# A change to a kernel

A Trainium2 kernel in raw Bass. Each change is traced through the code before it is run; then its result is given, and at the end why.

## The inputs

From the reference program:

~~~python
kernel_name = 'mk_perceiver_d1_seqx_r8_22f2fb'
~~~

The reference program's inputs, by name, type and shape:

~~~text
x: float32 [4, 128, 128]
ctx_1024: float32 [4, 2048, 128]
mask_Bx1xSxS2_if1: int32 [4, 1, 128, 2048]
L0_xattn_Wq: float32 [128, 128]
L0_xattn_bq: float32 [128]
L0_xattn_Wk: float32 [128, 128]
L0_xattn_bk: float32 [128]
L0_xattn_Wv: float32 [128, 128]
L0_xattn_bv: float32 [128]
L0_xattn_Wo: float32 [128, 128]
L0_xattn_bo: float32 [128]
L0_attn_wq: float32 [128, 128]
L0_attn_bq: float32 [128]
L0_attn_wk: float32 [128, 128]
L0_attn_bk: float32 [128]
L0_attn_wv: float32 [128, 128]
L0_attn_bv: float32 [128]
L0_ffn_W_exp: float32 [128, 512]
L0_ffn_b_exp: float32 [512]
L0_ffn_up_weights: float32 [9, 256, 2, 2]
L0_ffn_up_bias: float32 [512]
L0_ffn_down_weights: float32 [9, 256, 2, 2]
L0_ffn_W_con: float32 [512, 128]
L0_ffn_b_con: float32 [128]
L0_ffn_down_bias: float32 [128]
~~~

## The kernel

This version passes the check below. Parts that the changes do not touch are left out, as marked.

~~~python
from contextlib import ExitStack
import concourse.bass as bass
from concourse import mybir
F32 = mybir.dt.float32
BF16 = mybir.dt.bfloat16
I32 = mybir.dt.int32
ALU = mybir.AluOpType
ACT = mybir.ActivationFunctionType
# ... lines 9 to 19 stand in the diff
    KEYS = ctxT_in.shape[2]
    H, DK = 16, 8
    KT = KEYS // 128
    PAIRS = H // 2
    QUADS = H // 4
    G = B * QUADS
    CHUNKS = KEYS // 512
    WAVES = G * CHUNKS
    HID = w_exp.shape[1]
    HB = HID // 128
    STAGES = w_up.shape[0]
    VT = 3
    assert S == 128 and D == 128 and CHUNKS == 4 and HB == 4
    with ExitStack() as es:
        def sb(name, shape, dt=F32):
            return es.enter_context(nc.sbuf_tensor(name, shape, dt))
        def psum(name, shape):
            return es.enter_context(nc.psum_tensor(name, shape, F32))
        def sem(name):
            return es.enter_context(nc.semaphore(name))
# ... lines 40 to 50 left out
        ident = sb("ident", [128, 128])
# ... lines 52 to 59 left out
        ctxT = sb("ctxT", [128, 2, KEYS])
        kparts = sb("kparts", [128, 3, KEYS], BF16)
        krest = sb("krest", [128, 2, 512])
        kstack = sb("kstack", [128, 2, PAIRS, KEYS], BF16)
        qstack = sb("qstack", [128, PAIRS, B * S], BF16)
# ... lines 65 to 112 left out
        mask_sb = kstack[:, 0, :, :].rearrange("p a k -> p (a k)").bitcast(I32).rearrange("p (b k) -> p b k", b=B)
        g_mem = kstack[:].rearrange("p a b k -> p (a b k)").bitcast(F32)
        g_kT, g_keep, g_drop, g_s, g_pT, g_v, g_mask = (g_mem[:, KEYS * i:KEYS * i + KEYS] for i in range(7))
        g_q, g_qh, g_heads, g_negmax, g_sum = (g_mem[:, a:b] for a, b in (
# ... lines 117 to 121 left out
        in_x, in_x1, in_wq, in_wk, in_wv, in_rows, in_tail = map(sem, ("in_x", "in_x1", "in_wq", "in_wk", "in_wv", "in_rows", "in_tail"))
        in_ctx = [[sem(f"in_ctx{i}{c}") for c in range(CHUNKS)] for i in range(2)]
        in_block, in_ffn, in_row, row_out = sem("in_block"), sem("in_ffn"), sem("in_row"), sem("row_out")
        in_stage = [sem("in_stage0"), sem("in_stage1")]
        q_out = [sem("q_out0"), sem("q_out1")]
        q_in = [sem("q_in0"), sem("q_in1")]
        q_in_first = sem("q_in_first")
        k_out = [sem(f"k_out{c}") for c in range(CHUNKS)]
# ... lines 130 to 136 stand in the diff
        act = sem("act_chain")
        stage_done = sem("stage_done")
        consts = sem("consts")
        var_ready, rstd_ready, xn_ready, xnT_ps, xnT_ready, q_ps, qf_ready, q_split = map(
            sem, ("var_ready", "rstd_ready", "xn_ready", "xnT_ps", "xnT_ready", "q_ps", "qf_ready", "q_split"))
        k_ps, k1_ready, krest_ready, k2_ready, k3_ready, v_ps, v_ready, vt_ones = map(
            sem, ("k_ps", "k1_ready", "krest_ready", "k2_ready", "k3_ready", "v_ps", "v_ready", "vt_ones"))
        a_ps, a_max, pv_done = map(sem, ("a_ps", "a_max", "pv_done"))
        b_ps = [sem("b_ps0"), sem("b_ps1")]
        p_ready = [sem("p_ready0"), sem("p_ready1")]
        negmax_ready, mparts_ready, m_ps, m_ready = map(sem, ("negmax_ready", "mparts_ready", "m_ps", "m_ready"))
        oT_ready, o_ps, osum_ready, att_ready = map(sem, ("oT_ready", "o_ps", "osum_ready", "att_ready"))
        tail_ps, tail_sb, t_var, t_rs, x1v_ready, xo_ready, t_xn_ready, s_max_ready = map(
            sem, ("tail_ps", "tail_sb", "t_var", "t_rs", "x1v_ready", "xo_ready", "t_xn_ready", "s_max_ready"))
        up_b_ready, down_ready, out_bias_ready, up_ps, gelu_ready, dn_tps, w_dn_ready, dn_ps, y_ready = map(
            sem, ("up_b_ready", "down_ready", "out_bias_ready", "up_ps", "gelu_ready", "dn_tps", "w_dn_ready", "dn_ps", "y_ready"))
        mask_in = sem("mask_in")
        mask_read, low_ready, low_ps, low_read, flag_ready = map(
            sem, ("mask_read", "low_ready", "low_ps", "low_read", "flag_ready"))
        q_saved, g_in_q, g_in_mask, g_mask_read, g_k_ready, g_qh_ready, g_s_ps, g_max_ready, g_p_ready = map(
            sem, ("q_saved", "g_in_q", "g_in_mask", "g_mask_read", "g_k_ready", "g_qh_ready", "g_s_ps", "g_max_ready", "g_p_ready"))
        g_pT_ps, g_pT_ready, g_o_ps, g_o_read, g_dve = map(
            sem, ("g_pT_ps", "g_pT_ready", "g_o_ps", "g_o_read", "g_dve"))
        def chain_of(eng, s):
            n = [0]
            def link(ins, wait=True):
                n[0] += 1
                ins.then_inc(s, 1)
                if wait:
                    eng.wait_ge(s, n[0])
            return link
# ... lines 168 to 179 left out
        def shared_task(n, place):
            b, at = divmod(n, CHUNKS * QUADS)
# ... lines 182 to 217 left out
        bank_of, before, last = {}, {}, {}
        free_at = [0, 0, 0, 0]
        def give(task, bank, at):
# ... lines 221 to 224 left out
            free_at[bank] = at + turns(task)
# ... lines 226 to 230 left out
        at = 0
        for n in range(WAVES):
            for e in range(2):
                for task in (("key", n, e, 1), ("key", n, e, 0), shared_task(n, e)):
                    if task:
                        give(task, min(range(4), key=lambda i: free_at[i]), at)
                        at += 1
        for task in [("out", G - 1, "out", 0)] + [("tail", B - 1, what, 0) for what in TAIL]:
            give(task, 2, at)
        G_PREP = [("k", c) for c in range(CHUNKS)] + [("v", c) for c in range(CHUNKS)]
        general = [t for b in range(B, 2 * B) for t in [("prep", b) + p for p in G_PREP] + [("tail", b, what, 0) for what in TAIL]]
        before[general[0]] = (y_ready, B)
# ... lines 243 to 249 stand in the diff
        WARM, FILL, KEEP = 24, 28, 12
        UP_BANK = (ps_c[:, 0, :], ps_c[:, 1, :], ps_c[:, 2, :], ps_a[:, 3, :])
        DOWN_BANK = (ps_a[:, 0, :], ps_a[:, 1, :], ps_o[:], ps_m)
# ... lines 253 to 255 left out
        PIECES = [("blocks", 0)] + [("stage", n) for n in range(STAGES)] + [("row", 0)] + [("stage", n) for n in range(STAGES, 2 * STAGES)]
# ... lines 257 to 261 left out
        pieces_of[-1] = pieces_of[-1] + PIECES[at_piece:]
        def masked(eng):
# ... lines 264 to 284 stand in the diff
            part = Q_PART[s0]
            eng.wait_ge(q_split, 3 * i + part + 1)
            eng.dma_start(q_scratch[DK * s0:DK * (s0 + n), :, sl].rearrange("(s d) h c -> (d h) s c", s=n),
                          qparts[:, part:part + 1, sl].broadcast_to([128, n, S * (b1 - b0)])).then_inc(q_out[i], 16)
        def get_q(eng, i, heads, p0, p1, done):
            b0, b1 = PHASES[i]
            sl = slice(S * b0, S * b1)
            eng.wait_ge(zeros_ready[i], 1)
# ... lines 293 to 299 stand in the diff
                if b >= 2:
                    sp.wait_ge(v_ps, CHUNKS * (b - 2) + c + 1)
                    sp.wait_ge(k_ps, CHUNKS * (b - 2) + c + 1)
                sl = slice(512 * c, 512 * c + 512)
                sp.dma_start(ctxT[:, b % 2, sl], ctxT_in[b % B, :, sl]).then_inc(in_ctx[b % 2][c], 16)
            sp.dma_start(x_sb[:, 0, :], x[0]).then_inc(in_x, 16)
            load_ctx(0, 0)
            sp.dma_start(x_sb[:, 1:B, :], x[1:B].rearrange("b s d -> s b d")).then_inc(in_x1, 16)
            sp.dma_start(wq_sb[:], w_q).then_inc(in_wq, 16)
# ... lines 309 to 347 stand in the diff
                load_ctx(2, c)
            sp.dma_start(rows[:].rearrange("p r d -> p (r d)"), bias_rows.partition_broadcast(128)).then_inc(in_rows, 16)
# ... lines 350 to 375 stand in the diff
                for z in range(QUADS):
# ... lines 377 to 384 stand in the diff
                sp.dma_start(mask_sb[:, m, :], mask[m, 0]).then_inc(mask_in, 16)
            def store(turn):
                for b in range(B):
                    sp.wait_ge(y_ready, B * turn + b + 1)
                    sp.dma_start(out[b], y_sb[:, b, :]).then_inc(y_out, 16)
# ... lines 390 to 396 stand in the diff
                    if b >= 1:
                        sp.wait_ge(g_mask_read, b)
# ... lines 399 to 403 left out
        def _(gp):
            link = chain_of(gp, pool)
            link(nc.gpsimd.memset(ident[:], 0.0))
            link(nc.gpsimd.affine_select(out=ident[:], in_=ident[:], compare_op=ALU.not_equal, fill=1.0, base=0,
                                         pattern=[[-1, 128]], channel_multiplier=1))
# ... lines 409 to 415 stand in the diff
                sl = slice(512 * c, 512 * c + 512)
                nc.gpsimd.tensor_copy(kparts[:, 1, sl], krest[:, c % 2, :]).then_inc(k2_ready, 1)
            def split_third(b, c):
                n = CHUNKS * b + c
                gp.wait_ge(k2_ready, n + 1)
                sl = slice(512 * c, 512 * c + 512)
                nc.gpsimd.tensor_tensor(kparts[:, 0, sl], krest[:, c % 2, :], kparts[:, 1, sl],
                                        ALU.subtract).then_inc(k3_ready, 1)
            def split_max(g):
# ... lines 425 to 428 left out
                part = mparts[:, i, :, :].rearrange("q e (h c) -> q e h c", h=2)
                if g == 0:
                    gp.wait_ge(consts, 3)
                link(nc.gpsimd.tensor_copy(part[:, :, :, MAX_ROW], negmax[:, i, :, :]))
                link(nc.gpsimd.tensor_tensor(mrest[:, i, :, :], negmax[:, i, :, :], part[:, :, :, MAX_ROW], ALU.subtract))
                link(nc.gpsimd.tensor_copy(part[:, :, :, MAX_ROW + 1], mrest[:, i, :, :]))
                nc.gpsimd.tensor_tensor(part[:, :, :, MAX_ROW + 2], mrest[:, i, :, :], part[:, :, :, MAX_ROW + 1],
# ... lines 436 to 439 left out
            def add_value_bias(b):
                gp.wait_ge(in_rows, 16)
                nc.gpsimd.tensor_tensor(x1v[:], x1[:], rows[:, 1, :], ALU.add).then_inc(x1v_ready, 1)
            def load_stage(n):
                src = w_up[n] if n < STAGES else w_down[2 * STAGES - 1 - n]
                gp.dma_start(stage_w[:, n % 2, :], src.partition_broadcast(128)).then_inc(in_stage[n % 2], 16)
            def butterfly(s, by_row, y, turn, weights, done=None):
                weights = weights.rearrange("p (n s i j) -> p n i j s", s=s, i=2, j=2)
                parts, _, size = y.shape
                yr = y[:, turn % 2, :].rearrange("p (n i s) -> p n i s", i=2, s=s)
                shape = [parts, size // (2 * s), 2, s]
                first, second = (yr[:, :, e:e + 1, :].broadcast_to(shape) for e in range(2))
# ... lines 452 to 454 left out
                link(nc.gpsimd.tensor_tensor(va, w0, first, ALU.mult), wait=False)
                link(nc.gpsimd.tensor_tensor(vb, w1, second, ALU.mult))
                added = nc.gpsimd.tensor_tensor(y[:, (turn + 1) % 2, :], a, b, ALU.add)
                if done is None:
                    link(added)
                else:
                    added.then_inc(done, 1)
                    if turn + 2 < 2 * STAGES:
                        load_stage(turn + 2)
            def piece(what, n):
# ... lines 465 to 471 left out
                elif what == "row":
# ... lines 473 to 477 left out
                    for i in range(HB):
                        link(nc.gpsimd.tensor_copy(up_bcol[BLOCK * i:BLOCK * i + BLOCK, :],
                                                   row_y[:, (STAGES - INNER) % 2, :].rearrange("c (j k) -> c k j", k=4)[:, i, :]))
                    nc.gpsimd.tensor_tensor(up_bcol[:], up_bcol[:], ub_col[:], ALU.add).then_inc(up_b_ready, 1)
# ... lines 482 to 494 left out
            def split_q(i):
                sl = slice(S * PHASES[i][0], S * PHASES[i][1])
                gp.wait_ge(qf_ready, i + 1)
                nc.gpsimd.tensor_copy(qparts[:, 0, sl], qf[:, sl]).then_inc(q_split, 1)
                gp.wait_ge(q_split, 3 * i + 1)
                link(nc.gpsimd.tensor_tensor(qrest[:, sl], qf[:, sl], qparts[:, 0, sl], ALU.subtract))
                nc.gpsimd.tensor_copy(qparts[:, 1, sl], qrest[:, sl]).then_inc(q_split, 1)
                gp.wait_ge(q_split, 3 * i + 2)
                nc.gpsimd.tensor_tensor(qparts[:, 2, sl], qrest[:, sl], qparts[:, 1, sl], ALU.subtract).then_inc(q_split, 1)
# ... lines 504 to 508 left out
                split_third(0, c)
            nc.gpsimd.memset(mparts[:], 0.0).then_inc(consts, 1)
# ... lines 511 to 517 stand in the diff
            for c in range(CHUNKS - 1):
                split_second(1, c)
                split_third(1, c)
            K_AT = {wave // CHUNKS: task for (wave, place), task in PREP_AT.items() if task[2] == "k"}
            for g in range(G):
                b, z = divmod(g, QUADS)
# ... lines 524 to 533 left out
                if g == 0:
                    load_stage(0)
                    load_stage(1)
                    for i in range(1, QUADS):
# ... lines 538 to 540 left out
                if g == 2:
# ... lines 542 to 544 left out
                    nc.gpsimd.tensor_tensor(xo_sb[:], x_sb[:], rows[:, 0:1, :].broadcast_to([128, B, D]), ALU.add).then_inc(xo_ready, 1)
                    nc.gpsimd.tensor_tensor(out_bias[:], rows[:, 2, :], rows[:, 3, :], ALU.add).then_inc(out_bias_ready, 1)
# ... lines 547 to 555 left out
        def _(act_e):
            link = chain_of(act_e, act)
            def take(task, src):
                kind, b, what, c = task
                n = CHUNKS * b + c
                sl = slice(512 * c, 512 * c + 512)
                if what == "max":
                    act_e.wait_ge(m_ps, b + 1)
                    g_b, z = divmod(b, QUADS)
                    for h in range(2):
                        at = 64 * h + MAX_ROW
                        nc.scalar.copy(qstack[at:at + MROWS, 2 * z:2 * z + 2, S * g_b:S * g_b + S],
                                       src[at:at + MROWS, 0:128].bitcast(BF16).rearrange("m (e s) -> m e s", e=2)).then_inc(m_ready, 1)
                elif what == "k" and b >= B:
                    act_e.wait_ge(k_ps, n + 1)
                    nc.scalar.activation(g_kT[:, sl], src, ACT.Identity, bias=cols[:, 1:2]).then_inc(g_k_ready, 1)
                elif what == "v" and b >= B:
                    act_e.wait_ge(v_ps, n + 1)
                    nc.scalar.copy(g_v[:, sl], src).then_inc(v_ready, 1)
                elif what == "k":
                    act_e.wait_ge(k_ps, n + 1)
# ... lines 577 to 583 stand in the diff
                    if b >= VT:
                        act_e.wait_ge(pv_done, CHUNKS * QUADS * (b - VT + 1))
                    nc.scalar.copy(vt[:, b % VT, 4 * c:4 * c + 4, :, 0:DK],
                                   src.rearrange("p (t h d) -> p t h d", t=4, h=H)).then_inc(v_ready, 1)
                elif kind == "tail":
                    if what in ("project", "self_out"):
                        return
                    act_e.wait_ge(tail_ps, len(TAIL) * b + TAIL.index(what) + 1)
                    if what == "turn_att":
                        nc.scalar.activation(attT[:], src[:, 0:S], ACT.Identity, bias=cols[:, 2:3]).then_inc(tail_sb, 1)
                    elif what == "turn_x1":
                        nc.scalar.copy(t_xnT[:], src[:, 0:S]).then_inc(tail_sb, 1)
                    elif what == "qkv":
                        link(nc.scalar.activation(s_qT[:], src[:, 0:S], ACT.Identity, bias=abq_s[:], scale=float(D) ** -0.5), wait=False)
                        link(nc.scalar.activation(s_kT[:], src[:, S:2 * S], ACT.Identity, bias=cols[:, 4:5]), wait=False)
                        nc.scalar.copy(s_v[:], src[:, 2 * S:2 * S + D]).then_inc(tail_sb, 1)
                    elif what == "scores":
                        act_e.wait_ge(s_max_ready, b + 1)
                        nc.scalar.activation(s_p[:], src[:, 0:S], ACT.Exp, bias=s_negmax[:],
                                             accum_out=s_sum[:]).then_inc(tail_sb, 1)
                    elif what == "turn_p":
                        nc.scalar.copy(s_pT[:], src[:, 0:S]).then_inc(tail_sb, 1)
                    elif what == "turn_x2":
                        nc.scalar.copy(f_xnT[:, S * (b % B):S * (b % B) + S], src[:, 0:S]).then_inc(tail_sb, 1)
            def exp_half(n, e, h):
                act_e.wait_ge(b_ps[h], 2 * n + e + 1)
                if n >= 2 and (e, h) == (0, 1):
                    act_e.wait_ge(pv_done, n - 1)
                nc.scalar.activation(probs[:, n % 2, e, h, :], ring(("key", n, e, h)), ACT.Exp).then_inc(p_ready[h], 1)
            def take_outputs(g):
                act_e.wait_ge(pv_done, CHUNKS * (g + 1))
                if g >= 2:
                    act_e.wait_ge(o_ps, g - 1)
                nc.scalar.copy(oT[:, g % 2, :], ps_o[:, 0:S]).then_inc(oT_ready, 1)
            def take_xn(i):
                b0, b1 = PHASES[i]
                act_e.wait_ge(xnT_ps, i + 1)
                nc.scalar.copy(xnT[:, S * b0:S * b1], ps_o[:, S * b0:S * b1]).then_inc(xnT_ready, 1)
            act_e.dma_start(wk_sb[:], w_k).then_inc(in_wk, 16)
            act_e.dma_start(cols[:], bias_cols).then_inc(in_wk, 16)
            act_e.wait_ge(consts, 2)
# ... lines 625 to 649 stand in the diff
            take(("prep", 1, "k", 0), K1_BANK)
            for n in range(WAVES):
                g, c = divmod(n, CHUNKS)
# ... lines 653 to 670 left out
            def hidden(turn, i, j0, j1):
                b0, b1 = FFN_PHASES[i]
                sl = slice(S * b0, S * b1)
                act_e.wait_ge(up_b_ready, 1)
                for j in range(j0, j1):
                    act_e.wait_ge(up_ps, HB * (2 * turn + i) + j + 1)
                    nc.scalar.activation(f_h[:, j, sl], UP_BANK[j][:, sl], ACT.Gelu,
# ... lines 678 to 691 left out
            with masked(act_e):
                act_e.wait_ge(y_out, 16 * B)
                for b in range(B):
                    for what, c in G_PREP:
                        take(("prep", B + b, what, c), ps_m)
                    with act_e.Fori(0, H) as h:
                        n = h + H * b + 1
                        act_e.wait_ge(g_max_ready, n)
                        nc.scalar.activation(g_s, g_s, ACT.Exp, bias=g_negmax, accum_out=g_sum).then_inc(g_p_ready, 1)
                        act_e.wait_ge(g_pT_ps, n)
# ... lines 702 to 708 left out
        def _(ve):
            link = chain_of(ve, dve)
            def split_rest(b, c, src):
                n = CHUNKS * b + c
                sl = slice(512 * c, 512 * c + 512)
                ve.wait_ge(k1_ready, n + 1)
                if n >= 2:
                    ve.wait_ge(k3_ready, n - 1)
                nc.vector.scalar_tensor_tensor(out=krest[:, c % 2, :], in0=src, scalar=cols[:, 1:2],
                                               in1=kparts[:, 2, sl], op0=ALU.add, op1=ALU.subtract).then_inc(krest_ready, 1)
            def split_second(c):
                ve.wait_ge(krest_ready, c + 1)
                nc.vector.tensor_copy(kparts[:, 1, 512 * c:512 * c + 512], krest[:, c % 2, :]).then_inc(k2_ready, 1)
            def wave_max(m, e):
                g, c = divmod(m, CHUNKS)
                for h in range(2):
                    n = 4 * m + 2 * e + h
                    ve.wait_ge(a_ps, n + 1)
                    nc.vector.tensor_reduce(smax[:, g % 2, e, h, c:c + 1], ps_c[:, n % 3, :], AX.X, ALU.max).then_inc(a_max, 1)
# ... lines 728 to 733 left out
            def take_sums(g):
                ve.wait_ge(o_ps, g + 1)
                b, z = divmod(g, QUADS)
                src = ring(("out", g, "out", 0))[:, 0:128].rearrange("q (j d) -> q j d", j=4)[:, :, 0:DK + 1]
                nc.vector.tensor_copy(osum[:, b % 2, 4 * z:4 * z + 4, :], src).then_inc(osum_ready, 1)
            def normalise(b):
                if b < B:
                    ve.wait_ge(osum_ready, QUADS * (b + 1))
# ... lines 742 to 748 left out
            def take(task, src):
# ... lines 750 to 760 left out
                if what == "project":
# ... lines 762 to 765 left out
                    nc.vector.tensor_tensor(x1[:], src[:, 0:D], xo_sb[:, b % B, :], ALU.add).then_inc(tail_sb, 1)
                    ve.wait_ge(tail_sb, len(TAIL) * b + TAIL.index(what) + 1)
                    tail_stats(x1[:])
                elif what == "scores":
                    nc.vector.tensor_reduce(s_negmax[:], src[:, 0:S], AX.X, ALU.max, negate=True).then_inc(s_max_ready, 1)
                elif what == "self_out":
                    nc.vector.scalar_tensor_tensor(out=x2[:, b % B, :], in0=src[:, 0:D], scalar=s_rsum[:], in1=x1v[:],
                                                   op0=ALU.mult, op1=ALU.add).then_inc(tail_sb, 1)
# ... lines 774 to 783 left out
            def search_mask(b):
                ve.wait_ge(mask_in, 16 * B)
                nc.vector.tensor_reduce(mask_min[:, b:b + 1], mask_sb[:, b, :], AX.X, ALU.min,
                                        apply_absolute_value=True).then_inc(mask_read, 1)
            def lowest_mask():
                ve.wait_ge(mask_read, B)
                nc.vector.tensor_reduce(mask_low[:], mask_min[:], AX.X, ALU.min).then_inc(low_ready, 1)
            def set_flag():
                ve.wait_ge(low_ps, 1)
                nc.vector.tensor_reduce(flag_f[:], ps_o[0:1, 0:128], AX.X, ALU.min).then_inc(low_read, 1)
                ve.wait_ge(low_read, 1)
                nc.vector.tensor_scalar(flag[:], flag_f[:], 0.0, None, ALU.is_equal).then_inc(flag_ready, 1)
            def take_q(i):
                sl = slice(S * PHASES[i][0], S * PHASES[i][1])
                ve.wait_ge(q_ps, i + 1)
                nc.vector.tensor_scalar(qf[:, sl], ps_m[:, sl], cols[:, 0:1], float(DK) ** -0.5, ALU.add, ALU.mult).then_inc(qf_ready, 1)
            def split_q(i):
                sl = slice(S * PHASES[i][0], S * PHASES[i][1])
                ve.wait_ge(qf_ready, i + 1)
                nc.vector.tensor_copy(qparts[:, 0, sl], qf[:, sl]).then_inc(q_split, 1)
                ve.wait_ge(q_split, 3 * i + 1)
                link(nc.vector.tensor_tensor(qrest[:, sl], qf[:, sl], qparts[:, 0, sl], ALU.subtract))
                nc.vector.tensor_copy(qparts[:, 1, sl], qrest[:, sl]).then_inc(q_split, 1)
                ve.wait_ge(q_split, 3 * i + 2)
                nc.vector.tensor_tensor(qparts[:, 2, sl], qrest[:, sl], qparts[:, 1, sl], ALU.subtract).then_inc(q_split, 1)
            def stats_x(i):
                b0, b1 = PHASES[i]
                ve.wait_ge((in_x, in_x1)[i], 16)
                for b in range(b0, b1):
                    link(nc.vector.bn_stats(stats[:, b, :], x_sb[:, b, :]), wait=(b == b1 - 1))
                for b in range(b0, b1):
                    link(nc.vector.bn_aggr(moments[:, b, :], stats[:, b, :]), wait=(b == b1 - 1))
                nc.vector.tensor_scalar_add(moments[:, b0:b1, 1], moments[:, b0:b1, 1], EPS).then_inc(var_ready, 1)
            def norm_x(i):
                b0, b1 = PHASES[i]
                ve.wait_ge(rstd_ready, i + 1)
                for b in range(b0, b1):
# ... lines 821 to 827 stand in the diff
            ve.wait_ge(in_wk, 32)
            split_rest(0, 0, K_BANK[0])
            split_second(0)
# ... lines 831 to 844 left out
            for n in range(WAVES):
                g, c = divmod(n, CHUNKS)
                b, z = divmod(g, QUADS)
# ... lines 848 to 853 left out
                if between and between[0] == "out":
                    take_sums(between[1])
                    if between[1] % QUADS == QUADS - 1:
                        normalise(between[1] // QUADS)
# ... lines 858 to 879 left out
            def add_bias(b0, b1):
                link(nc.vector.tensor_tensor(x2b[:, b0:b1, :], x2[:, b0:b1, :],
                                             out_bias[:].unsqueeze(1).broadcast_to([128, b1 - b0, D]), ALU.add))
            def result(turn, b):
                ve.wait_ge(dn_ps, B * turn + b + 1)
                nc.vector.tensor_tensor(y_sb[:, b, :], DOWN_BANK[b][:, 0:D], x2b[:, b, :], ALU.add).then_inc(y_ready, 1)
# ... lines 886 to 899 left out
                for b in range(B):
                    result(turn, b)
# ... lines 902 to 908 stand in the diff
                    nc.vector.tensor_scalar(g_drop, g_mask.bitcast(I32), 0.0, None, ALU.is_equal).then_inc(g_mask_read, 1)
                    ve.wait_ge(g_mask_read, b + 1)
                    link(nc.vector.tensor_scalar(g_keep, g_drop, -1.0, 1.0, ALU.mult, ALU.add))
                    LINKS = 2 * CHUNKS
                    with ve.Fori(0, H) as h:
                        n = h + H * b + 1
                        nc.vector.tensor_scalar(g_qh, g_q[:, S * b:S * b + S], g_heads[:, bass.ds(h, 1)], None,
                                                ALU.mult).then_inc(g_qh_ready, 1)
                        ve.wait_ge(g_s_ps, n)
                        for c in range(CHUNKS):
                            sl = slice(512 * c, 512 * c + 512)
                            nc.vector.tensor_tensor(g_s[:, sl], g_bank(c), g_keep[:, sl], ALU.mult).then_inc(g_dve, 1)
                            ve.wait_ge(g_dve, (n - 1) * LINKS + 2 * c + 1)
                            nc.vector.scalar_tensor_tensor(out=g_s[:, sl], in0=g_drop[:, sl], scalar=-1e9, in1=g_s[:, sl],
                                                           op0=ALU.mult, op1=ALU.add).then_inc(g_dve, 1)
                        ve.wait_ge(g_dve, n * LINKS)
                        nc.vector.tensor_reduce(g_negmax, g_s, AX.X, ALU.max, negate=True).then_inc(g_max_ready, 1)
                        ve.wait_ge(g_o_ps, n)
                        sums = osum[:, b % 2, :, :]
                        nc.vector.tensor_copy(sums[:, bass.ds(h, 1), 0:DK], ps_m[:, 0:DK].unsqueeze(1)).then_inc(g_o_read, 1)
                        nc.vector.tensor_copy(sums[:, bass.ds(h, 1), DK:DK + 1], g_sum.unsqueeze(1)).then_inc(g_o_read, 1)
                    ve.wait_ge(g_o_read, 2 * H * (b + 1))
# ... lines 931 to 935 left out
        def _(pe):
            def put(task, dst):
                kind, b, what, c = task
                n = CHUNKS * b + c
                if what == "out":
                    pe.wait_ge(oT_ready, b + 1)
                    nc.tensor.transpose(dst[:, 0:128], oT[:, b % 2, :], ident[:]).then_inc(o_ps, 1)
                elif what == "max":
                    pe.wait_ge(mparts_ready, b + 1)
                    for e in range(2):
                        ins = nc.tensor.transpose(dst[:, 64 * e:64 * e + 64].bitcast(BF16), mparts[:, b % 2, e, :], identb[:])
                    ins.then_inc(m_ps, 1)
                elif what == "down":
                    pe.wait_ge(stage_done, 2 * STAGES)
                    for j in range(HB):
                        ins = nc.tensor.transpose(dst[:, 128 * j:128 * j + 128], down_y[:, 0, 128 * j:128 * j + 128], ident[:])
                    ins.then_inc(dn_tps, 1)
                elif what == "k":
                    pe.wait_ge(in_ctx[b % 2][c], 16 * (b // 2 + 1))
                    pe.wait_ge(in_wk, 32)
                    nc.tensor.matmul(dst, wk_sb[:], ctxT[:, b % 2, 512 * c:512 * c + 512], start=True, stop=True).then_inc(k_ps, 1)
                elif what == "v":
                    pe.wait_ge(in_ctx[b % 2][c], 16 * (b // 2 + 1))
                    pe.wait_ge(in_wv, 16)
                    for t in range(4):
                        key = 512 * c + 128 * t
                        ins = nc.tensor.matmul(dst[:, 128 * t:128 * t + 128], ctxT[:, b % 2, key:key + 128], wv_sb[:],
                                               start=True, stop=True)
                    ins.then_inc(v_ps, 1)
                elif what == "turn_att":
                    pe.wait_ge(att_ready, b + 1)
                    nc.tensor.transpose(dst[:, 0:S], att[:], ident[:]).then_inc(tail_ps, 1)
                elif what == "project":
                    pe.wait_ge(in_tail, 64)
                    nc.tensor.matmul(dst[:, 0:D], attT[:], wo_sb[:], start=True, stop=True).then_inc(tail_ps, 1)
                elif what in ("turn_x1", "turn_x2"):
                    pe.wait_ge(t_xn_ready, 2 * b + 1 + (what == "turn_x2"))
                    nc.tensor.transpose(dst[:, 0:S], t_xn[:], ident[:]).then_inc(tail_ps, 1)
                elif what == "qkv":
                    nc.tensor.matmul(dst[:, 0:S], aq_sb[:], t_xnT[:], start=True, stop=True)
                    nc.tensor.matmul(dst[:, S:2 * S], ak_sb[:], t_xnT[:], start=True, stop=True)
                    nc.tensor.matmul(dst[:, 2 * S:2 * S + D], t_xnT[:], av_sb[:], start=True, stop=True).then_inc(tail_ps, 1)
                elif what == "scores":
                    nc.tensor.matmul(dst[:, 0:S], s_qT[:], s_kT[:], start=True, stop=True).then_inc(tail_ps, 1)
                elif what == "turn_p":
                    nc.tensor.transpose(dst[:, 0:S], s_p[:], ident[:]).then_inc(tail_ps, 1)
                elif what == "self_out":
                    nc.tensor.matmul(dst[:, 0:D], s_pT[:], s_v[:], start=True, stop=True).then_inc(tail_ps, 1)
            def put_shared(task, dst=ps_m):
# ... lines 985 to 987 left out
                put(task, dst)
            def by_query(m, e, h):
                g, c = divmod(m, CHUNKS)
                b, z = divmod(g, QUADS)
                p = 2 * z + e
# ... lines 993 to 1010 stand in the diff
                g, c = divmod(n, CHUNKS)
                b, z = divmod(g, QUADS)
                p = 2 * z + e
                if c == 0:
# ... lines 1015 to 1021 stand in the diff
                                           qstack[at, p, S * b:S * b + S], start=True, stop=True)
                ins.then_inc(b_ps[h], 1)
            def pair_by_key(n, e):
                g, c = divmod(n, CHUNKS)
                b, z = divmod(g, QUADS)
                if c == 0 and e == 0:
                    pe.wait_ge(m_ready, 2 * (g + 1))
                for h in (1, 0):
                    pe.wait_ge(*before["key", n, e, h])
# ... lines 1031 to 1037 stand in the diff
                            ins.then_inc(b_ps[h], 1)
            def outputs(n):
                g, c = divmod(n, CHUNKS)
                b, z = divmod(g, QUADS)
# ... lines 1042 to 1050 left out
                for t in range(4):
                    for e in range(2):
                        for h in range(2):
                            j = 2 * e + h
                            ins = nc.tensor.matmul(ps_o[32 * j:32 * j + DK + 1, 0:S], vt[:, b % VT, 4 * c + t, 4 * z + j, :],
# ... lines 1056 to 1058 left out
            def turn_xn(i):
                for b in range(*PHASES[i]):
                    pe.wait_ge(xn_ready, b + 1)
                    ins = nc.tensor.transpose(ps_o[:, S * b:S * b + S], xn[:, b, :], ident[:])
                ins.then_inc(xnT_ps, 1)
            def project_q(i):
                sl = slice(S * PHASES[i][0], S * PHASES[i][1])
                pe.wait_ge(xnT_ready, i + 1)
                nc.tensor.matmul(ps_m[:, sl], wq_sb[:], xnT[:, sl], start=True, stop=True).then_inc(q_ps, 1)
            def keep_clock(n, dst):
                for i in range(n):
                    nc.tensor.transpose(dst.bitcast(BF16), identb[:], identb[:])
# ... lines 1071 to 1142 left out
            def last_tail(turn):
# ... lines 1144 to 1147 left out
                for what in TAIL:
# ... lines 1149 to 1153 left out
                    elif what == "turn_x1":
                        if turn == 0:
                            pe.wait_ge(low_ready, 1)
                            nc.tensor.transpose(ps_o[0:1, 0:128], mask_low[:], ident[:]).then_inc(low_ps, 1)
# ... lines 1158 to 1169 left out
            with masked(pe):
                for b in range(B):
# ... lines 1172 to 1175 left out
                    with pe.Fori(0, H) as h:
                        n = h + H * b + 1
# ... lines 1178 to 1182 left out
                        for t in range(KT):
                            ins = nc.tensor.transpose(g_bank(t // 4)[:, 128 * (t % 4):128 * (t % 4) + 128],
                                                      g_s[:, 128 * t:128 * t + 128], ident[:])
                        ins.then_inc(g_pT_ps, 1)
                        pe.wait_ge(g_pT_ready, n)
                        for t in range(KT):
                            ins = nc.tensor.matmul(ps_m[:, 0:DK], g_pT[:, 128 * t:128 * t + 128],
                                                   g_v[:, bass.ds(h * DK + D * t, DK)], start=(t == 0), stop=(t == KT - 1))
                        ins.then_inc(g_o_ps, 1)
                    pe.wait_ge(g_o_read, 2 * H * (b + 1))
# ... lines 1193 to 1195 left out
def kernel(**inputs):
    import numpy as np
    import concourse.bacc as bacc
    from concourse.bass_utils import run_bass_kernel_spmd
    def arr(name):
        return np.asarray(inputs[name])
    def flat(a):
        return a.reshape(1, -1)
    heads, dk = 16, 8
    perm = np.arange(heads * dk).reshape(heads, dk).T.reshape(-1)
    w_up = arr("L0_ffn_up_weights")
    stages = len(w_up)
    w_up = w_up.reshape(stages, -1)
    width = w_up.shape[1] // 2
    inner, span = 5, 32
    arrays = {
# ... lines 1212 to 1218 stand in the diff
        "w_block": w_up[:inner].reshape(inner, width // span, 2 * span).transpose(1, 0, 2),
        "w_row": w_up[inner:].reshape(stages - inner, width // (2 * span), span, 4).transpose(2, 0, 1, 3).reshape(span, stages - inner, -1),
# ... lines 1221 to 1228 stand in the diff
    nc = bacc.Bacc("TRN2", target_bir_lowering=False, num_devices=1)
    aps = [nc.dram_tensor(f"in_{n}", a.shape, mybir.dt.from_np(a.dtype), kind="ExternalInput").ap() for n, a in arrays.items()]
    shape = arrays["x"].shape
# ... lines 1232 to 1238 stand in the diff
    got = run_bass_kernel_spmd(nc, [{f"in_{n}": a for n, a in arrays.items()}], core_ids=[0])
    return got.results[0]["out_x"]
~~~

## The check

Each version is built for the chip and then run in the instruction-level simulator with its race detector on. The run must end, and the outputs must be finite and agree with the reference within bounds. A version can fail by a data race, a semaphore race, a deadlock, NaN or inf, wrong values, a read of memory that it has not written, or a refusal by the build. The simulator fills memory that was never written with NaN and refuses most reads of bytes that still belong to an earlier tile.

## Change 1, to the kernel above

~~~diff
--- before.py
+++ after.py
@@ -9,11 +9,12 @@
 AX = mybir.AxisListType
 EPS = 1e-5
 MAX_ROW, MROWS = 0, 3
-ROW = (3, 11, 19, 27, 35, 43)
-ROWS = 51
+SLOTS, FOOT = 48, 8
+MEM_ROWS = SLOTS + FOOT
+SLOT_ROW = (64 - SLOTS, 64 + FOOT)
+HEAD_ROWS = (slice(0, 64), slice(64, 64 + MEM_ROWS))
 K_PART = (2, 1, 0, 0, 1, 0)
 Q_PART = (0, 0, 0, 2, 1, 1)
-K_LOADS = ((3, 32, 0), (35, 16, 8))
 def perceiver_block(nc, x, ctxT_in, mask, w_q, w_k, w_v, w_o, a_wqT, a_wkT, a_wvT, w_exp, b_exp, w_up, w_block, w_row,
                     up_bias, w_down, w_conT, bias_cols, bias_rows, out, q_scratch, k_scratch, q_full, row_scratch):
     B, S, D = x.shape
@@ -130,7 +131,7 @@
         k_in_first = [sem(f"k_in_first{c}") for c in range(CHUNKS)]
         k_in = [[sem(f"k_in{i}{z}") for z in range(QUADS)] for i in range(2)]
         zeros_ready = [sem("zeros_ready0"), sem("zeros_ready1")]
-        ones_ready = sem("ones_ready")
+        ones_ready, ones_out = sem("ones_ready"), sem("ones_out")
         y_out = sem("y_out")
         dve = sem("dve_chain")
         pool = sem("pool_chain")
@@ -243,7 +244,7 @@
         for task, earlier in zip(general[1:], general):
             before[task] = freed_by(earlier)
         def k_loaded(b, z):
-            return k_in[b % 2][z], 64 * (b // 2 + ((b % 2, z) != (0, 0)))
+            return k_in[b % 2][z], 16 * (b // 2 + ((b % 2, z) != (0, 0)))
         def ring(task):
             return ps_a[:, bank_of[task], :]
         PHASES = ((0, 1), (1, B))
@@ -264,21 +265,22 @@
             eng.wait_ge(flag_ready, 1)
             return eng.If(eng.value_load(flag[:], min_val=0, max_val=1) == 1)
         block = es.enter_context(nc.Block())
-        def put_k(eng, b, c, slot):
-            eng.wait_ge(*((k3_ready, CHUNKS * b + c + 1) if slot == 0 else (k1_ready, CHUNKS * b + c + 1)))
+        def put_ones(eng, b):
+            eng.wait_ge(ones_ready, 1)
+            dst = k_scratch[b].rearrange("(p e) r k -> e p r k", e=2)[0][:, SLOTS:MEM_ROWS, :]
+            eng.dma_start(dst, kstack[0:PAIRS, 0, 0:1, :].broadcast_to([PAIRS, FOOT, KEYS])).then_inc(ones_out, 16)
+        def put_k(eng, b, c, part):
+            eng.wait_ge((k1_ready, k2_ready, k3_ready)[part], CHUNKS * b + c + 1)
             sl = slice(512 * c, 512 * c + 512)
-            src = kparts[:, 0:2, sl] if slot == 0 else kparts[:, 2:3, sl].broadcast_to([128, 2, 512])
-            eng.dma_start(k_scratch[b, 8 * slot:8 * slot + 16, :, sl].rearrange("(i d) h k -> (d h) i k", i=2), src).then_inc(k_out[c], 16)
-        def get_k(eng, b, z, c0, c1, done, heads=(0, 1)):
-            if b < 2:
-                eng.wait_ge(ones_ready, QUADS * b + z + 1)
+            for s in range(len(K_PART)):
+                if K_PART[s] == part:
+                    eng.dma_start(k_scratch[b, :, DK * s:DK * s + DK, sl], kparts[:, 2 - part, sl]).then_inc(k_out[c], 16)
+        def get_k(eng, b, z, c0, c1, done):
+            eng.wait_ge(ones_out, 16 * (b + 1))
             for c in range(c0, c1):
-                eng.wait_ge(k_out[c], 32 * (b + 1))
-            for row, n, r in K_LOADS:
-                for h in heads:
-                    src = k_scratch[b, r:r + n, :, 512 * c0:512 * c1].rearrange("r (z e h) k -> r z e h k", z=QUADS, e=2)
-                    eng.dma_start(kstack[64 * h + row:64 * h + row + n, b % 2, 2 * z:2 * z + 2, 512 * c0:512 * c1],
-                                  src[:, z, :, h, :]).then_inc(done, 16)
+                eng.wait_ge(k_out[c], 96 * (b + 1))
+            src = k_scratch[b].rearrange("(p e) r k -> (e r) p k", e=2)[:, 2 * z:2 * z + 2, 512 * c0:512 * c1]
+            eng.dma_start(kstack[SLOT_ROW[0]:128, b % 2, 2 * z:2 * z + 2, 512 * c0:512 * c1], src).then_inc(done, 16)
         def put_q(eng, i, s0, n):
             b0, b1 = PHASES[i]
             sl = slice(S * b0, S * b1)
@@ -293,7 +295,7 @@
             eng.wait_ge(q_out[i], 48)
             for h in heads:
                 src = q_scratch[:, 2 * p0:2 * p1, sl].rearrange("r (p h) c -> r p h c", h=2)
-                eng.dma_start(qstack[64 * h + ROW[0]:64 * h + ROWS, p0:p1, sl], src[:, :, h, :]).then_inc(done, 16)
+                eng.dma_start(qstack[SLOT_ROW[h]:SLOT_ROW[h] + SLOTS, p0:p1, sl], src[:, :, h, :]).then_inc(done, 16)
         @block.sync
         def _(sp):
             def load_ctx(b, c):
@@ -309,39 +311,46 @@
             for c in range(1, CHUNKS):
                 load_ctx(0, c)
             sp.dma_start(wv_sb[:], w_v).then_inc(in_wv, 16)
+            put_ones(sp, 0)
+            put_k(sp, 0, 0, 1)
             put_q(sp, 0, 0, 3)
-            put_k(sp, 0, 0, 0)
+            put_k(sp, 0, 0, 2)
             put_q(sp, 0, 4, 2)
             put_q(sp, 0, 3, 1)
-            get_k(sp, 0, 0, 0, 1, k_in_first[0], (0,))
-            put_k(sp, 0, 1, 0)
+            put_k(sp, 0, 1, 1)
+            get_k(sp, 0, 0, 0, 1, k_in_first[0])
+            put_k(sp, 0, 1, 2)
             get_q(sp, 0, (0,), 0, 2, q_in_first)
+            put_k(sp, 0, 2, 1)
+            put_k(sp, 0, 2, 2)
+            put_k(sp, 0, 3, 1)
+            get_k(sp, 0, 0, 1, 2, k_in_first[1])
+            put_k(sp, 0, 3, 2)
             for c in range(2, CHUNKS):
-                put_k(sp, 0, c, 0)
-            for c in range(1, CHUNKS):
-                get_k(sp, 0, 0, c, c + 1, k_in_first[c], (0,))
+                get_k(sp, 0, 0, c, c + 1, k_in_first[c])
             get_q(sp, 0, (0,), 2, PAIRS, q_in[0])
-            get_k(sp, 0, 1, 0, CHUNKS, k_in[0][1], (0,))
+            get_k(sp, 0, 1, 0, CHUNKS, k_in[0][1])
             for c in range(CHUNKS):
                 load_ctx(1, c)
-            get_k(sp, 0, 2, 0, CHUNKS, k_in[0][2], (0,))
+            get_k(sp, 0, 2, 0, CHUNKS, k_in[0][2])
+            put_ones(sp, 1)
             sp.dma_start(block_y[:, 0, :], b_exp.rearrange("o (p c) -> (o p) c", p=BLOCKS)).then_inc(in_block, 16)
             sp.dma_start(block_w[:], w_block).then_inc(in_block, 16)
-            get_k(sp, 0, 3, 0, CHUNKS, k_in[0][3], (0,))
-            for slot in (2, 0):
-                put_k(sp, 1, 0, slot)
+            get_k(sp, 0, 3, 0, CHUNKS, k_in[0][3])
+            for part in range(3):
+                put_k(sp, 1, 0, part)
             for c in range(2):
                 load_ctx(2, c)
             for c in range(1, CHUNKS - 1):
-                for slot in (2, 0):
-                    put_k(sp, 1, c, slot)
+                for part in range(3):
+                    put_k(sp, 1, c, part)
             put_q(sp, 1, 0, 3)
             put_q(sp, 1, 4, 2)
             put_q(sp, 1, 3, 1)
             sp.dma_start(q_full, qf[:]).then_inc(q_saved, 16)
             sp.dma_start(up_y[:, 0, :], w_exp).then_inc(in_ffn, 16)
-            for slot in (2, 0):
-                put_k(sp, 1, CHUNKS - 1, slot)
+            for part in range(3):
+                put_k(sp, 1, CHUNKS - 1, part)
             get_q(sp, 1, (0, 1), 0, PAIRS, q_in[1])
             get_k(sp, 1, 0, 0, CHUNKS, k_in[1][0])
             for c in range(2, CHUNKS):
@@ -350,26 +359,28 @@
             get_k(sp, 1, 1, 0, CHUNKS, k_in[1][1])
             for dst, src in ((wo_sb, w_o), (aq_sb, a_wqT), (ak_sb, a_wkT), (av_sb, a_wvT)):
                 sp.dma_start(dst[:], src).then_inc(in_tail, 16)
-            for slot in (2, 0):
-                put_k(sp, 2, 0, slot)
+            for b in range(2, B):
+                put_ones(sp, b)
+            for part in range(3):
+                put_k(sp, 2, 0, part)
             sp.dma_start(down_y[:, STAGES % 2, :], w_conT).then_inc(in_ffn, 16)
             sp.dma_start(row_w[:], w_row).then_inc(in_ffn, 16)
             sp.dma_start(ub_col[:], up_bias).then_inc(in_ffn, 16)
             get_k(sp, 1, 2, 0, CHUNKS, k_in[1][2])
             for c in range(2):
                 load_ctx(3, c)
-            for slot in (2, 0):
-                put_k(sp, 2, 1, slot)
+            for part in range(3):
+                put_k(sp, 2, 1, part)
             get_k(sp, 1, 3, 0, CHUNKS, k_in[1][3])
             for c in range(2, CHUNKS):
                 load_ctx(3, c)
-            for slot in (2, 0):
-                put_k(sp, 2, 2, slot)
+            for part in range(3):
+                put_k(sp, 2, 2, part)
             sp.wait_ge(row_out, 16)
             sp.dma_start(row_y[:, 0, :], row_scratch.rearrange("o (p c) -> c (o p)", c=BLOCK),
                          allow_slow_non_contiguous=True).then_inc(in_row, 16)
-            for slot in (2, 0):
-                put_k(sp, 2, CHUNKS - 1, slot)
+            for part in range(3):
+                put_k(sp, 2, CHUNKS - 1, part)
             for b in range(2, B):
                 for h in range(2):
                     sp.wait_ge(b_ps[h], 2 * CHUNKS * QUADS * (b - 1))
@@ -377,8 +388,8 @@
                     get_k(sp, b, z, 0, CHUNKS, k_in[b % 2][z])
                 if b + 1 < B:
                     for c in range(CHUNKS):
-                        for slot in (2, 0):
-                            put_k(sp, b + 1, c, slot)
+                        for part in range(3):
+                            put_k(sp, b + 1, c, part)
             for h in range(2):
                 sp.wait_ge(b_ps[h], 2 * CHUNKS * QUADS * (B - 1))
             for m in range(B):
@@ -390,7 +401,7 @@
             store(0)
             with masked(sp):
                 sp.wait_ge(y_out, 16 * B)
-                sp.dma_start(g_q, q_full).then_inc(g_in_q, 16)
+                sp.dma_start(g_q, q_full.rearrange("(d h) c -> h d c", h=H)).then_inc(g_in_q, 16)
                 for b in range(B):
                     for c in range(CHUNKS):
                         load_ctx(B + b, c)
@@ -409,7 +420,7 @@
             nc.gpsimd.tensor_copy(identb[:], ident[:]).then_inc(consts, 1)
             nc.gpsimd.memset(neg_half[:], -0.5).then_inc(consts, 1)
             def set_ones(i, z):
-                nc.gpsimd.memset(kstack[0:64 + MROWS, i, 2 * z:2 * z + 2, :].bitcast(F32), 1.0019378662109375).then_inc(ones_ready, 1)
+                nc.gpsimd.memset(kstack[0:SLOT_ROW[0], i, 2 * z:2 * z + 2, :].bitcast(F32), 1.0019378662109375).then_inc(ones_ready, 1)
             def split_second(b, c):
                 n = CHUNKS * b + c
                 gp.wait_ge(krest_ready, n + 1)
@@ -511,7 +522,7 @@
             gp.wait_ge(xn_ready, B)
             for z in range(1, QUADS):
                 set_ones(0, z)
-            nc.gpsimd.memset(qstack[0:64 + MROWS, :, S:B * S].bitcast(F32), 0.0).then_inc(zeros_ready[1], 1)
+            nc.gpsimd.memset(qstack[0:SLOT_ROW[1], :, S:B * S].bitcast(F32), 0.0).then_inc(zeros_ready[1], 1)
             split_q(1)
             set_ones(1, 0)
             split_max(0)
@@ -577,7 +588,7 @@
                     if b == 0:
                         act_e.wait_ge(in_wk, 32)
                     else:
-                        act_e.wait_ge(k_out[c], 32 * b)
+                        act_e.wait_ge(k_out[c], 96 * b)
                     nc.scalar.activation(kparts[:, 2, sl], src, ACT.Identity, bias=cols[:, 1:2]).then_inc(k1_ready, 1)
                 elif what == "v":
                     act_e.wait_ge(v_ps, n + 1)
@@ -625,25 +636,19 @@
             nc.scalar.activation(table_row[:], neg_half[:, 0:1], ACT.Exp)
             take(("prep", 0, "k", 0), K_BANK[0])
             take_xn(0)
-            put_k(act_e, 0, 0, 2)
+            put_k(act_e, 0, 0, 0)
             for c in range(1, CHUNKS):
                 take(("prep", 0, "k", c), K_BANK[c])
-                put_k(act_e, 0, c, 2)
+                put_k(act_e, 0, c, 0)
             link(nc.scalar.mul(abq_s[:], cols[:, 3:4], float(D) ** -0.5))
             act_e.wait_ge(vt_ones, 1)
             take(("prep", 0, "v", 0), V_BANK[0])
-            get_k(act_e, 0, 0, 0, 1, k_in_first[0], (1,))
             get_q(act_e, 0, (1,), 0, 2, q_in_first)
             for c in range(1, CHUNKS):
                 take(("prep", 0, "v", c), V_BANK[c])
-            for c in range(1, CHUNKS):
-                get_k(act_e, 0, 0, c, c + 1, k_in_first[c], (1,))
             get_q(act_e, 0, (1,), 2, PAIRS, q_in[0])
-            get_k(act_e, 0, 1, 0, CHUNKS, k_in[0][1], (1,))
             take_xn(1)
-            get_k(act_e, 0, 2, 0, CHUNKS, k_in[0][2], (1,))
             take(("prep", 1, "v", 0), V_BANK[0])
-            get_k(act_e, 0, 3, 0, CHUNKS, k_in[0][3], (1,))
             take(("prep", 1, "v", 1), V_BANK[1])
             take(("max", 0, "max", 0), ps_m)
             take(("prep", 1, "v", 2), V_BANK[2])
@@ -821,7 +826,7 @@
                     nc.vector.tensor_scalar(xn[:, b, :], x_sb[:, b, :], moments[:, b, 0:1], rstd[:, b:b + 1],
                                             ALU.subtract, ALU.mult).then_inc(xn_ready, 1)
             nc.vector.memset(vt[:, :, :, :, DK:DK + 1], 1.0).then_inc(vt_ones, 1)
-            nc.vector.memset(qstack[0:64 + MROWS, :, 0:S].bitcast(F32), 0.0).then_inc(zeros_ready[0], 1)
+            nc.vector.memset(qstack[0:SLOT_ROW[1], :, 0:S].bitcast(F32), 0.0).then_inc(zeros_ready[0], 1)
             stats_x(0)
             norm_x(0)
             stats_x(1)
@@ -902,7 +907,7 @@
             last_tail(0)
             with masked(ve):
                 ve.wait_ge(y_out, 16 * B)
-                link(nc.vector.tensor_reduce(g_heads, ident[:].rearrange("p (d h) -> p h d", d=DK), AX.X, ALU.add))
+                link(nc.vector.tensor_reduce(g_heads, ident[:].rearrange("p (h d) -> p h d", d=DK), AX.X, ALU.add))
                 ve.wait_ge(g_in_q, 16)
                 for b in range(B):
                     ve.wait_ge(g_in_mask, 16 * (b + 1))
@@ -993,18 +998,21 @@
                 if (e, h) == (0, 0):
                     if g == 0:
                         if c == 0:
+                            pe.wait_ge(ones_ready, 1)
                             pe.wait_ge(q_in_first, 32)
-                        pe.wait_ge(k_in_first[c], 64)
+                        pe.wait_ge(k_in_first[c], 16)
                     elif c == 0:
                         if g == 1:
                             pe.wait_ge(q_in[0], 32)
+                        if b < 2:
+                            pe.wait_ge(ones_ready, QUADS * b + z + 1)
                         pe.wait_ge(*k_loaded(b, z))
                         if (b, z) == (1, 0):
                             pe.wait_ge(q_in[1], 32)
                 n = 4 * m + 2 * e + h
                 if n >= 3:
                     pe.wait_ge(a_max, n - 2)
-                at = slice(64 * h, 64 * h + ROWS)
+                at = HEAD_ROWS[h]
                 nc.tensor.matmul(ps_c[:, n % 3, :], qstack[at, p, S * b:S * b + S],
                                  kstack[at, b % 2, p, 512 * c:512 * c + 512], start=True, stop=True).then_inc(a_ps, 1)
             def by_key(n, e, h):
@@ -1015,7 +1023,7 @@
                     pe.wait_ge(m_ready, 2 * (g + 1))
                 pe.wait_ge(*before["key", n, e, h])
                 dst = ring(("key", n, e, h))
-                at = slice(64 * h, 64 * h + ROWS)
+                at = HEAD_ROWS[h]
                 for t in range(4):
                     key = 512 * c + 128 * t
                     ins = nc.tensor.matmul(dst[:, 128 * t:128 * t + 128], kstack[at, b % 2, p, key:key + 128],
@@ -1031,7 +1039,7 @@
                 for t in range(4):
                     key = 512 * c + 128 * t
                     for h in (1, 0):
-                        at = slice(64 * h, 64 * h + ROWS)
+                        at = HEAD_ROWS[h]
                         ins = nc.tensor.matmul(ring(("key", n, e, h))[:, 128 * t:128 * t + 128], kstack[at, b % 2, 2 * z + e, key:key + 128],
                                                qstack[at, 2 * z + e, S * b:S * b + S], start=True, stop=True)
                         if t == 3:
@@ -1212,7 +1220,7 @@
         "x": arr("x"),
         "ctxT": arr("ctx_1024").transpose(0, 2, 1),
         "mask": arr("mask_Bx1xSxS2_if1"),
-        "w_q": arr("L0_xattn_Wq")[:, perm], "w_k": arr("L0_xattn_Wk")[:, perm], "w_v": arr("L0_xattn_Wv"), "w_o": arr("L0_xattn_Wo"),
+        "w_q": arr("L0_xattn_Wq")[:, perm], "w_k": arr("L0_xattn_Wk"), "w_v": arr("L0_xattn_Wv"), "w_o": arr("L0_xattn_Wo"),
         "a_wqT": arr("L0_attn_wq").T, "a_wkT": arr("L0_attn_wk").T, "a_wvT": arr("L0_attn_wv").T,
         "w_exp": arr("L0_ffn_W_exp"), "b_exp": flat(arr("L0_ffn_b_exp")),
         "w_up": w_up,
@@ -1221,8 +1229,8 @@
         "up_bias": arr("L0_ffn_up_bias").reshape(-1, 128).T,
         "w_down": arr("L0_ffn_down_weights").reshape(len(arr("L0_ffn_down_weights")), -1),
         "w_conT": arr("L0_ffn_W_con").T,
-        "bias_cols": np.stack([arr("L0_xattn_bq")[perm], arr("L0_xattn_bk")[perm]]
-                              + [arr(n) for n in ("L0_xattn_bv", "L0_attn_bq", "L0_attn_bk")], axis=1),
+        "bias_cols": np.stack([arr("L0_xattn_bq")[perm]]
+                              + [arr(n) for n in ("L0_xattn_bk", "L0_xattn_bv", "L0_attn_bq", "L0_attn_bk")], axis=1),
         "bias_rows": np.concatenate([arr(n) for n in ("L0_xattn_bo", "L0_attn_bv", "L0_ffn_b_con", "L0_ffn_down_bias")]),
     }
     arrays = {n: np.ascontiguousarray(a) for n, a in arrays.items()}
@@ -1232,7 +1240,7 @@
     keys = arrays["ctxT"].shape[2]
     out = nc.dram_tensor("out_x", shape, F32, kind="ExternalOutput").ap()
     q_scratch = nc.dram_tensor("q_scratch", (48, heads, shape[0] * shape[1]), BF16).ap()
-    k_scratch = nc.dram_tensor("k_scratch", (shape[0], 32, heads, keys), BF16).ap()
+    k_scratch = nc.dram_tensor("k_scratch", (shape[0], heads, MEM_ROWS, keys), BF16).ap()
     q_full = nc.dram_tensor("q_full", (128, shape[0] * shape[1]), F32).ap()
     row_scratch = nc.dram_tensor("row_scratch", arrays["b_exp"].shape, F32).ap()
     perceiver_block(nc, *aps, out, q_scratch, k_scratch, q_full, row_scratch)
~~~

### Trace

1. The hunks in order.
- Constants: SLOTS=48, FOOT=8, MEM_ROWS=56, SLOT_ROW=(16, 72), HEAD_ROWS=(0:64, 64:120). ROW, ROWS and K_LOADS go.
- New semaphore `ones_out`.
- `k_loaded` counts 16 in place of 64.
- `put_ones` is new. `put_k` works per part with `k_out` at 96 per batch. `get_k` is one DMA into kstack[16:128].
- `get_q` writes at SLOT_ROW.
- The sp program is reordered, with `put_ones` for 0, 1, then 2 and 3.
- `g_q` is loaded reordered.
- `set_ones` covers 0:16; the qstack zeros cover 0:72.
- The act `k` take waits 96*b; act loses its `get_k` calls.
- `g_heads` is regrouped.
- PE waits for `ones_ready` and `k_in_first` at 16, and slices by HEAD_ROWS.
- Host: w_k and the bk bias lose `perm`; k_scratch becomes (B, 16, 56, KEYS).

2. Do the contraction rows agree? Head 0 takes partitions 0:64: kstack 0..15 hold ones and 16..63 the 48 slots. Head 1 takes 64:120: 64..71 come from the even head's foot, 72..119 are odd slots. In qstack the memset zeroes 0:72, then `get_q` fills 16:64 and 72:120 after `zeros_ready`. The max rows go to 0..2 and 64..66. The other rows of ones multiply zeros. Operands start at partitions 0 and 64, with 64 and 56 rows. The arithmetic agrees.

3. Do the slots hold the right parts? K_PART is (2,1,0,0,1,0), and `kparts[:, 2 - part, sl]` puts kparts index 0, 1, 2, 2, 1, 2 in slots 0 to 5. The removed loads gave four blocks 0, 1, 2, 2 and then 1, 2 from r=8. The order is the same.

4. Does the head order hold? With w_k and bk unpermuted, kparts partition 8h+d is head h, element d. The destination `k_scratch[b, :, DK * s:DK * s + DK, sl]` walks h, d, key, matching 128 source rows. On q's side `get_q` gives row (s d) of head 2p+h, so d agrees. In the masked branch `q_full.rearrange("(d h) c -> h d c", h=H)` yields h-major rows, and `g_heads` sums ident over 8h..8h+7. Both follow the new order.

5. Are those DMA shapes legal? [16,8,512] meets [128,512] with equal element counts; the SBUF side keeps its partitions in dim 0. Whether the builder demands equal shapes is not printed, and the Trainium skill does not say. No finding rests on it.

6. Do the k counts add up? Part 0 issues s=2,3,5, part 1 issues s=1,4, and part 2 issues s=0: six DMAs, 96. For b=0, act issues part 0 and sp parts 1 and 2. Batch b+1 cannot begin early, since act waits `act_e.wait_ge(k_out[c], 96 * b)` before the new k1, and k2 and k3 follow from k1. Each wait is for a full total.

7. Do the k_in counts add up? b=0, z=1: 16*(0+1)=16. b=1, z=0: 16. b=2, z=0: 16*(1+0)=16, the first use of k_in[0][0], as b=0, z=0 uses `k_in_first`. b=3, z=3: 32. One DMA each, so they agree.

8. Can the sp order deadlock? `put_ones(sp, 0)` needs the first `ones_ready`; the call `set_ones(0, 0)` lies in lines left out. All ctx loads of batch 0 and wv are already issued by then. `put_k(sp, 0, c, 1)` and part 2 need the k1, krest, k2, k3 chain, which needs those loads and act's k takes. `get_k(sp, 0, 0, 1, 2, ...)` needs k_out[1], whose parts 1 and 2 precede it on sp and whose part 0 comes from act before act's own q waits. No visible cycle appears.

9. Does PE see the ones? For g=0 it waits `ones_ready` 1, for g=1 2, for b=1, z=0 5, for g=7 8. For b of 2 or more rows 0..15 persist, because `get_k` starts at partition 16. The memset and the loads are disjoint, so dropping the old wait in `get_k` costs nothing.

10. Which foot bytes of k_scratch are written? `dst = k_scratch[b].rearrange("(p e) r k -> e p r k", e=2)[0][:, SLOTS:MEM_ROWS, :]` selects e=0: heads 0, 2, ..., 14, rows 48..55. `put_k` writes rows 0..47 of all heads. Rows 48..55 of heads 1, 3, ..., 15 have no writer in any hunk, and k_scratch is an internal DRAM tensor with no input data.

11. Are they read? `"(e r) p k"` makes 2*56=112 rows, and the destination `kstack[SLOT_ROW[0]:128, ...]` has 112 partitions. Source row e=1, r=48 lands in partition 120, and r=55 in 127. So the first `get_k(sp, 0, 0, 0, 1, ...)` reads 8 rows by 2 pairs by 512 keys of never-written DRAM and puts NaN into kstack 120..127. The last `get_k` does the same for batch 3.

12. Does NaN reach a result? HEAD_ROWS[1] stops at 120, so no matmul that slices by it takes rows 120..127. The mask load later rewrites all 128 partitions of `kstack[:, 0]`. Output values stay clean, so if a DMA may carry unwritten bytes this has no effect. The check, however, names a read of memory not written as a failure in itself.

13. Are the `ones_out` waits sound? `put_ones(sp, 1)` comes after sp has already seen 16, and get_k(1) waits for 32 before batches 2 and 3 are issued. Then `for b in range(2, B): put_ones(sp, b)` leaves two DMAs in flight on one semaphore. get_k(2) waits `16 * (b + 1)`=48, which 8 increments from each could meet. The Trainium skill's DMA page warns that two DMAs in flight sharing one semaphore can satisfy a wait before the earlier has landed, and that completion is not FIFO per issuing engine. The wait for 48 is a second, later fault.

14. Does the source of `put_ones` survive? kstack[0:8, 0, 0] is written by `set_ones(0, 0)` and next by the mask load, which follows get_k(3) and its wait for 64. It survives.

15. Weighing: the read of the odd heads' foot rows happens on every schedule at the first `get_k`, before the shared-semaphore wait of batch 2. The forecast is an unwritten read first and a semaphore race second. A pass remains possible if DMA reads of unwritten DRAM go unchecked and DMAs of one queue are taken as ordered.

Verdict before the run: it reads memory that it has not written, or goes out of bounds (chance of passing: 30 in 100).

### Result

The version produced NaN or inf.

~~~text
NonfiniteError: k_scratch has 8192 nan elements, 7.142857142857142%
~~~

## Trying a fix

Steps 10 and 11 found it: the first `get_k` reads 112 x 2 x 512 = 114688 elements of `k_scratch`; odd heads' foot rows, 8 x 2 x 512 = 8192, are unwritten, 7.142857 percent. All 16 heads need feet. Step 13's shared `ones_out` wait also needs mending.

~~~diff
--- before.py
+++ after.py
@@ -268,6 +268,6 @@
         def put_ones(eng, b):
             eng.wait_ge(ones_ready, 1)
-            dst = k_scratch[b].rearrange("(p e) r k -> e p r k", e=2)[0][:, SLOTS:MEM_ROWS, :]
-            eng.dma_start(dst, kstack[0:PAIRS, 0, 0:1, :].broadcast_to([PAIRS, FOOT, KEYS])).then_inc(ones_out, 16)
+            dst = k_scratch[b][:, SLOTS:MEM_ROWS, :]
+            eng.dma_start(dst, kstack[0:H, 0, 0:1, :].broadcast_to([H, FOOT, KEYS])).then_inc(ones_out, 16)
         def put_k(eng, b, c, part):
             eng.wait_ge((k1_ready, k2_ready, k3_ready)[part], CHUNKS * b + c + 1)
@@ -277,5 +277,5 @@
                     eng.dma_start(k_scratch[b, :, DK * s:DK * s + DK, sl], kparts[:, 2 - part, sl]).then_inc(k_out[c], 16)
         def get_k(eng, b, z, c0, c1, done):
-            eng.wait_ge(ones_out, 16 * (b + 1))
+            eng.wait_ge(ones_out, 16 * (b + 1 if b < 2 else B))
             for c in range(c0, c1):
                 eng.wait_ge(k_out[c], 96 * (b + 1))
~~~

`put_ones` now fills rows 48 to 55 of all 16 heads from kstack partitions 0 to 15, exactly those that `set_ones` covers, so all 112 rows of each load are written. Partitions 120 to 127 receive harmless ones. For batches 2 and 3 the wait counts all B transfers, which leaves no uncounted increment; all are issued earlier on sp, so it cannot deadlock. The remaining risk is a later fault that the early stop hid, in left-out lines or the masked branch. Chance of passing: 80 in 100.

The patched version passed the check.

The pass confirms that every row which the loads take now has a writer, so the patch cures the fault; no chip run was made. "All 16 heads need feet" is too strong: `HEAD_ROWS[1]` ends at 120, so the odd heads' feet could be left unread, and the patch writes rows that no attention matmul takes. It gives up no part of the change. The `ones_out` hunk was not run alone, so its need is argued from the code, not proven.

## Why change 1 failed

The rule that decides the case comes from the check: memory that was never written holds NaN, and a read of it can fail the version. The message shows that this covers the source of a DMA, even for bytes that no attention matmul takes.

Before the change, `K_LOADS` named only rows 0 to 31 of k_scratch, and `put_k` wrote all of them for every head. The ones came from a memset in kstack, so no padding passed through DRAM.

For this fault only the checker objects: the stray rows lie past the end of `HEAD_ROWS[1]`, and the mask load rewrites its half of kstack. The patch's writes to the odd heads' feet therefore change no output value. The wait on `ones_out` concerns other rows: the even heads' feet land in partitions 64 to 71, which `HEAD_ROWS[1]` takes.

The trace in hindsight. The forecast of failure was right, and so was the cause; it expected the report as an unwritten read, while the run reported NaN in that same source. Steps 10 and 11 decided it. The result settles step 12's doubt: a DMA may not carry unwritten bytes, even unused ones.

Step 8 rested on left-out lines for `set_ones(0, 0)`, and step 5 left the shape question open. The passing run shows that the builder takes these shapes and that the sp order does not deadlock.

Step 13's second fault, the wait for 48 with two DMAs in flight on `ones_out`, was not reached, since the run stopped at the first load. The increments of `put_ones(sp, 3)` are ordered neither after that wait nor after the increments that it counts. The patched version lacks it: for b of 2 or more it waits for `16 * B`, 64, the full total.

To carry over. When several loads are merged into one over a padded DRAM scratch layout, list the writer of every row that the merged load covers, padding included, even where no matmul reads the rows it lands in.
